# Reordering of the last attention pair's router and rank steps, the softmax and layernorm work around them, and the hand-over into the first shared-expert group

A Trainium2 kernel in raw Bass, reviewed for correctness before it was run.

## The reference

~~~python
import numpy as np
import jax
import jax.numpy as jnp
def _softmax(x, axis=-1):
    return jax.nn.softmax(x, axis=axis)
def _gelu(x):
    return jax.nn.gelu(x, approximate=True)
def _silu(x):
    return jax.nn.silu(x)
def _sigmoid(x):
    return jax.nn.sigmoid(x)
def _layernorm(x, axis=-1, eps=1e-05):
    m = jnp.mean(x, axis=axis, keepdims=True)
    v = jnp.var(x, axis=axis, keepdims=True)
    return (x - m) / jnp.sqrt(v + eps)
def _scatter_add(tgt, idx, src, axis=0):
    return tgt.at[idx].add(src)
def _segment_sum(src, seg, n):
    return jax.ops.segment_sum(src, seg, n)
kernel_name = 'mk_xattn_ffn_d1_seqx_r4_2b2fab'
def setup_inputs(seed: int=0):
    np.random.seed(seed)
    _w = jnp.asarray
    def _rec_inputs():
        import jax
        import jax.numpy as jnp
        _rk = jax.random.key(seed)
        x = -0.0002928 + 1 * jax.random.normal(jax.random.fold_in(_rk, 1), (16, 128, 256), jnp.float32)
        _lenS = 128 - jax.random.randint(jax.random.fold_in(_rk, 7), (16,), 0, max(1, 128 // 4) + 1, jnp.int32)
        _lenS2 = 128 - jax.random.randint(jax.random.fold_in(_rk, 8), (16,), 0, max(1, 128 // 4) + 1, jnp.int32)
        _ctx_1024P = jax.random.normal(jax.random.fold_in(_rk, 11), (16, 16, 256), jnp.float32)
        _ctx_1024c = jax.random.dirichlet(jax.random.fold_in(_rk, 511), 0.3 * jnp.ones((16,), jnp.float32), (16, 128))
        _ctx_1024t = jnp.einsum('bsk,bkd->bsd', _ctx_1024c, _ctx_1024P)
        _ctx_1024t = _ctx_1024t * jax.lax.rsqrt(jnp.mean(jnp.square(_ctx_1024t)) + 1e-12) * 0.953939
        ctx_1024 = -1.39393e-06 + 0.999914 * (_ctx_1024t + 0.3 * jax.random.normal(jax.random.fold_in(_rk, 611), (16, 128, 256), jnp.float32))
        _validS = jnp.arange(128)[None, :] < _lenS[:, None]
        _validS2 = jnp.arange(128)[None, :] < _lenS2[:, None]
        _causal = jnp.tril(jnp.ones((128, 128), dtype=bool))
        mask_Bx1x1xS2_ik0 = jnp.where(jnp.broadcast_to(_validS2[:, None, None, :], (16, 1, 1, 128)), 0, 1).astype(jnp.int32)
        mask_1x1xSxS2_ik0 = jnp.where(jnp.broadcast_to(_validS2[0:1, None, None, :], (1, 1, 128, 128)), 0, 1).astype(jnp.int32)
        return (x, ctx_1024, mask_Bx1x1xS2_ik0, mask_1x1xSxS2_ik0)
    x, ctx_1024, mask_Bx1x1xS2_ik0, mask_1x1xSxS2_ik0 = _rec_inputs()
    def _L0_xattn_setup():
        import jax, jax.numpy as jnp
        import numpy as np
        E, H = (256, 16)
        N, S, T = (2, 512, 512)
        key = jax.random.key(seed)
        ks = jax.random.split(key, 8)
        scale = 1.0 / np.sqrt(E)
        q = jax.random.normal(ks[0], (N, S, E), dtype=jnp.float32)
        k = jax.random.normal(ks[1], (N, T, E), dtype=jnp.float32)
        v = jax.random.normal(ks[2], (N, T, E), dtype=jnp.float32)
        pad_mask = jax.random.randint(ks[3], (N, 1, 1, T), 0, 2, dtype=jnp.int32)
        subsq_mask = jnp.tril(jnp.ones((S, T), dtype=jnp.int32))[None, None]
        Wq = jax.random.normal(ks[4], (E, E), dtype=jnp.float32) * scale
        Wk = jax.random.normal(ks[5], (E, E), dtype=jnp.float32) * scale
        Wv = jax.random.normal(ks[6], (E, E), dtype=jnp.float32) * scale
        bq = jnp.zeros((E,), dtype=jnp.float32)
        bk = jnp.zeros((E,), dtype=jnp.float32)
        bv = jnp.zeros((E,), dtype=jnp.float32)
        return {'query': q, 'key': k, 'value': v, 'pad_mask': pad_mask, 'subsq_mask': subsq_mask, 'Wq': Wq, 'bq': bq, 'Wk': Wk, 'bk': bk, 'Wv': Wv, 'bv': bv}
    _L0_xattn_all = _L0_xattn_setup()
    _L0_xattn_in = {k: v for k, v in _L0_xattn_all.items() if k in ('Wq', 'bq', 'Wk', 'bk', 'Wv', 'bv')}
    del _L0_xattn_all
    def _L0_ffn_setup():
        import jax, jax.numpy as jnp
        import numpy as np
        D = 256
        E = 12
        HS = 2 * D
        HR = 3 * D
        TAU = 1.5
        def _geglu(h):
            a, g = jnp.split(h, 2, axis=-1)
            return a * jax.nn.gelu(g, approximate=False)
        key = jax.random.key(seed)
        ks = jax.random.split(key, 12)
        def xavier(k, shape):
            fan_in, fan_out = (shape[-2], shape[-1])
            lim = jnp.sqrt(6.0 / (fan_in + fan_out))
            return jax.random.uniform(k, shape, jnp.float32, -lim, lim)
        x = jax.random.normal(ks[0], (2, 256, D), jnp.float32)
        Ws1 = xavier(ks[1], (D, 2 * HS))
        bs1 = jnp.zeros((2 * HS,), jnp.float32)
        Ws2 = xavier(ks[2], (HS, D))
        bs2 = jnp.zeros((D,), jnp.float32)
        We1 = xavier(ks[3], (E, D, 2 * HR))
        be1 = jnp.zeros((E, 2 * HR), jnp.float32)
        We2 = xavier(ks[4], (E, HR, D))
        be2 = jnp.zeros((E, D), jnp.float32)
        Wr = xavier(ks[5], (D, E))
        br = jnp.zeros((E,), jnp.float32)
        return {'x': x, 'Ws1': Ws1, 'bs1': bs1, 'Ws2': Ws2, 'bs2': bs2, 'We1': We1, 'be1': be1, 'We2': We2, 'be2': be2, 'Wr': Wr, 'br': br}
    _L0_ffn_all = _L0_ffn_setup()
    _L0_ffn_in = {k: v for k, v in _L0_ffn_all.items() if k in ('Ws1', 'bs1', 'Ws2', 'bs2', 'We1', 'be1', 'We2', 'be2', 'Wr', 'br')}
    del _L0_ffn_all
    return {'x': x, 'ctx_1024': ctx_1024, 'mask_Bx1x1xS2_ik0': mask_Bx1x1xS2_ik0, 'mask_1x1xSxS2_ik0': mask_1x1xSxS2_ik0, 'L0_xattn_Wq': _L0_xattn_in['Wq'], 'L0_xattn_bq': _L0_xattn_in['bq'], 'L0_xattn_Wk': _L0_xattn_in['Wk'], 'L0_xattn_bk': _L0_xattn_in['bk'], 'L0_xattn_Wv': _L0_xattn_in['Wv'], 'L0_xattn_bv': _L0_xattn_in['bv'], 'L0_ffn_Ws1': _L0_ffn_in['Ws1'], 'L0_ffn_bs1': _L0_ffn_in['bs1'], 'L0_ffn_Ws2': _L0_ffn_in['Ws2'], 'L0_ffn_bs2': _L0_ffn_in['bs2'], 'L0_ffn_We1': _L0_ffn_in['We1'], 'L0_ffn_be1': _L0_ffn_in['be1'], 'L0_ffn_We2': _L0_ffn_in['We2'], 'L0_ffn_be2': _L0_ffn_in['be2'], 'L0_ffn_Wr': _L0_ffn_in['Wr'], 'L0_ffn_br': _L0_ffn_in['br']}
def reference(x, ctx_1024, mask_Bx1x1xS2_ik0, mask_1x1xSxS2_ik0, L0_xattn_Wq, L0_xattn_bq, L0_xattn_Wk, L0_xattn_bk, L0_xattn_Wv, L0_xattn_bv, L0_ffn_Ws1, L0_ffn_bs1, L0_ffn_Ws2, L0_ffn_bs2, L0_ffn_We1, L0_ffn_be1, L0_ffn_We2, L0_ffn_be2, L0_ffn_Wr, L0_ffn_br):
    import jax
    import jax.numpy as jnp
    def _L0_xattn_ref(query, key, value, pad_mask, subsq_mask, Wq, bq, Wk, bk, Wv, bv):
        import jax, jax.numpy as jnp
        import numpy as np
        E, H = (256, 16)
        N, S, T = (2, 512, 512)
        n, s, e = query.shape
        t = value.shape[1]
        d = e // H
        q = (query @ Wq.T + bq).reshape(n, s, H, d).transpose(0, 2, 1, 3)
        k = (key @ Wk.T + bk).reshape(n, t, H, d).transpose(0, 2, 1, 3)
        v = (value @ Wv.T + bv).reshape(n, t, H, d).transpose(0, 2, 1, 3)
        att = jnp.einsum('bhsd,bhtd->bhst', q, k) / jnp.sqrt(jnp.float32(d))
        att = jnp.where(pad_mask == 0, jnp.float32(-1000000000.0), att)
        att = jnp.where(subsq_mask == 0, jnp.float32(-1000000000.0), att)
        prob = jax.nn.softmax(att, axis=-1)
        out = jnp.einsum('bhst,bhtd->bhsd', prob, v)
        return out.transpose(0, 2, 1, 3).reshape(n, s, e)
    def _L0_ffn_ref(x, Ws1, bs1, Ws2, bs2, We1, be1, We2, be2, Wr, br):
        import jax, jax.numpy as jnp
        import numpy as np
        D = 256
        E = 12
        HS = 2 * D
        HR = 3 * D
        TAU = 1.5
        def _geglu(h):
            a, g = jnp.split(h, 2, axis=-1)
            return a * jax.nn.gelu(g, approximate=False)
        B, T, Dm = x.shape
        xf = x.reshape(-1, Dm)
        ys = _geglu(xf @ Ws1 + bs1) @ Ws2 + bs2
        logits = (xf @ Wr + br) / TAU
        top_val, top_idx = jax.lax.top_k(logits, 2)
        top_w = jax.nn.softmax(top_val, axis=-1)
        onehot = jax.nn.one_hot(top_idx, E, dtype=x.dtype)
        w = jnp.einsum('nke,nk->ne', onehot, top_w)
        h = jnp.einsum('nd,edh->enh', xf, We1) + be1[:, None, :]
        act = _geglu(h)
        yE = jnp.einsum('enh,ehd->end', act, We2) + be2[:, None, :]
        yr = jnp.einsum('end,ne->nd', yE, w)
        return (ys + yr).reshape(B, T, Dm)
    x = x + _L0_xattn_ref(_layernorm(x, axis=-1), ctx_1024, ctx_1024, mask_Bx1x1xS2_ik0, mask_1x1xSxS2_ik0, L0_xattn_Wq, L0_xattn_bq, L0_xattn_Wk, L0_xattn_bk, L0_xattn_Wv, L0_xattn_bv)
    x = x + _L0_ffn_ref(_layernorm(x, axis=-1), L0_ffn_Ws1, L0_ffn_bs1, L0_ffn_Ws2, L0_ffn_bs2, L0_ffn_We1, L0_ffn_be1, L0_ffn_We2, L0_ffn_be2, L0_ffn_Wr, L0_ffn_br)
    return x
_drawn_inputs = setup_inputs
def setup_inputs(seed=0):
    import zlib
    import numpy as np
    out = dict(_drawn_inputs(seed))
    spreads = {'L0_xattn_bq': (0.0, 0.1),
     'L0_xattn_bk': (0.0, 0.1),
     'L0_xattn_bv': (0.0, 0.1),
     'L0_ffn_bs1': (0.0, 0.1),
     'L0_ffn_bs2': (0.0, 0.1),
     'L0_ffn_be1': (0.0, 0.1),
     'L0_ffn_be2': (0.0, 0.1),
     'L0_ffn_br': (0.0, 0.1)}
    factors = {}
    for name, (base, spread) in spreads.items():
        noise = np.random.default_rng([zlib.crc32(name.encode()), seed]).standard_normal(out[name].shape)
        drawn = base * np.exp(spread * noise) if base else spread * noise
        out[name] = jnp.asarray(drawn.astype(out[name].dtype))
    for name, factor in factors.items():
        out[name] = (out[name] * factor).astype(out[name].dtype)
    return out
~~~

## The kernel before

This version passed the check below.

Parts that the change does not touch are left out, as marked.

~~~python
import concourse.bass as bass
from concourse import mybir
P = 128
B, S, D = 16, 128, 256
H, HD = 16, 16
N = B * S
PAIRS = B // 2
E = 12
HR, HS = 3 * D, 2 * D
KC = D // P
TAU = 1.5
EPS = 1e-5
FILL = -1e30
TILES = N // P
SLOTS = (2 * N + (P - 1) * E + (E - 2)) // P
RING = 3
W1R, W2R = KC * 2 * HR, (HR // P) * D
W1S, W2S = KC * 2 * HS, (HS // P) * D
SLOT_W = 2 * (W1R + W2R)
VW = 2 * HD
ROWS = E + 2
SHARED_ROW, V_ROW = E, E + 1
C_ID, C_UP = 0, P
C_LOQ = 2 * P
C_LOB = C_LOQ + 1
C_ROW = C_LOB + 1
C_RANK = C_ROW + 1
C_SLOT = C_RANK + E
C_STEP = C_SLOT + SLOTS
C_REGION = C_STEP + E - 1
C_ALL = C_REGION + E
REGION = N
REGIONS = E + 1
def build(nc, x_d, ctx_d, pad_d, sub_d, wq_d, wk_d, wv_d, bq_d, bk_d, bias_d, bst_d, tab_d, ws1_d, ws2_d, w1_d,
# ... lines 35 to 37 left out
    ALU, ACT, AX = mybir.AluOpType, mybir.ActivationFunctionType, mybir.AxisListType
    vec, act, pool, pe_ = nc.vector, nc.scalar, nc.gpsimd, nc.tensor
    rows_in = nc.dram_tensor("rows_in", (REGIONS * REGION, D), f32, kind="Internal").ap()
    rows_out = nc.dram_tensor("rows_out", (SLOTS * P, D), f32, kind="Internal").ap()
# ... lines 42 to 188 left out
    ps_s = nc.alloc_psum_tensor("ps_s", [P, 4, 512], f32)
    ps_t = nc.alloc_psum_tensor("ps_t", [P, 2, 512], f32)
    ps_o = nc.alloc_psum_tensor("ps_o", [P, 512], f32)
    ps_x = nc.alloc_psum_tensor("ps_x", [P, 512], f32)
# ... lines 193 to 195 left out
    def sem(name):
        return nc.alloc_semaphore(name)
# ... lines 198 to 203 left out
    bias_cut_done, bias_ready, pmask = map(sem, ("bias_cut_done", "bias_ready", "pmask"))
    scores_ready, shifted, maxed, exp_done, pt_ready, pt_copied, pv_done, normed = map(sem, (
        "scores_ready", "shifted", "maxed", "exp_done", "pt_ready", "pt_copied", "pv_done", "normed"))
    ot_copied, ot_ready = sem("ot_copied"), sem("ot_ready")
    added, idents_ready, setup_ready = sem("added"), sem("idents_ready"), sem("setup_ready")
# ... lines 209 to 230 left out
    y_ready, y_done, shared_bias_in, sel_down_ready = map(sem, (
        "y_ready", "y_done", "shared_bias_in", "sel_down_ready"))
    y_half = sem("y_half")
    xg_ready, xg_hi, xg_lo, chunk_up, gated, hidden, hidden_hi, hidden_lo, down_done, sums_ready, sums_done = map(sem, (
        "xg_ready", "xg_hi", "xg_lo", "chunk_up", "gated", "hidden", "hidden_hi", "hidden_lo",
        "down_done", "sums_ready", "sums_done"))
    raw1_in, raw2_in, conv_hi, converted = map(sem, ("raw1_in", "raw2_in", "conv_hi", "converted"))
    gathered = [sem(f"gathered{t}") for t in range(TILES)]
    combined, stored = sem("combined"), sem("stored")
    PROJ = ["k0", "k1", "q0", "q1", "v"]
    AHEAD = ["cT", "xT"]
    HI = ["k0", "k1", "q0", "q1", "cT", "xT"]
    LAST_HI = 6
    FIRST = ["cT", "k0", "xT", "k1", "q0", "q1", "v"]
    first_bank = [ps_x[:, :], ps_t[:, 1, :]] + [ps_s[:, j, :] for j in range(4)] + [ps_x[:, :]]
    def twice(raw):
        return raw[:, :, :].rearrange("p c (h o d) -> p (c h) o d", o=1, d=HD).broadcast_to([P, KC * H, 2, HD])
    def two_wide(w):
        return w[:, :, :].rearrange("p c (h r d) -> p (c h) r d", r=2, d=HD)
    MASK_A, MASK_STEP = 2, 4
    BATCHES = ((0, 8), (8, 12), (12, 16))
    BATCH_OF = {PAIRS - 2: 0, PAIRS - 1: 1}
    def batch_in(p):
        return BATCH_OF.get(p) if isinstance(p, int) else None
    def order(p, first, last):
        if last:
            return ["n", "r", "l"]
        if first:
            return AHEAD + PROJ + AHEAD
        todo = ["k0", "k1", "q0"] + (["n"] if batch_in(p) is not None else []) + ["q1", "v"]
        return todo + (["r", "l"] if isinstance(p, int) and p == PAIRS - 2 else ["cT", "r", "xT", "l"])
    def base_of(p, first):
        if first:
            return len(FIRST)
        return 9 * p + len(FIRST) + sum(1 for q in BATCH_OF if isinstance(p, int) and q < p) \
            - (2 if isinstance(p, int) and p == PAIRS - 1 else 0)
    def index_of(s, p, first, last, again=False):
        todo = order(p, first, last)
        return base_of(p, first) + (todo.index(s, todo.index(s) + 1) if again else todo.index(s))
    def bank_of(s, p, par, first, last, again=False):
        return index_of(s, p if isinstance(p, int) else par, first, last, again) % 2
    def hi_index(s, p, first, again=False):
        if first:
            return LAST_HI + (AHEAD + ["k0", "k1", "q0", "q1"] + AHEAD).index(s, 3 if again else 0)
        return LAST_HI + 8 + (p - 1) * 6 + HI.index(s)
    def each_pair(eng, body):
        body(0, 0, True, False)
        with eng.Fori(0, (PAIRS - 4) // 2) as i:
            body(i * 2 + 1, 1, False, False)
            body(i * 2 + 2, 0, False, False)
        body(PAIRS - 3, 1, False, False)
        body(PAIRS - 2, 0, False, False)
        body(PAIRS - 1, 1, False, True)
    UNITS = 4 * PAIRS
    PIECES = HR // D
    CHUNKS = HS // P
    FRONT_G = 3
    GROUPS = TILES // 2
    FRONT = 2 * FRONT_G
    BACK_PLACE = E % RING
# ... lines 291 to 294 left out
    FILLS, FILL_ROWS = 8, REGIONS * REGION // (8 * P)
    PAIR_STEPS_END = base_of(PAIRS - 1, False) + len(order(PAIRS - 1, False, True))
    block = nc.Block()
    with block:
        @block.sync
        def _(sp):
# ... lines 301 to 361 left out
            def load_slot(s, par):
                row = row_of(s)
                if not (isinstance(s, int) and s < 2):
                    sp.wait_ge(xt_ready, s - 1)
                sp.dma_start(xrow[:, par, :], rows_in[bass.ds(row, P), :]).then_inc(xrow_in[par], 16)
# ... lines 367 to 386 left out
        def _(pe):
# ... lines 388 to 393 left out
            def step(s, pp, idx, bank, first=False, parts=(0, 1)):
                if not first and 0 in parts:
                    pe.wait_ge(xb_free, idx - 1)
                ps = first_bank[idx] if first else step_bank[bank]
                if s == "xT":
                    pe.wait_ge(xn1_ready, pp + 1)
                    last = transposes(ps, xn1, 2)
# ... lines 401 to 453 left out
            def scores(p, par, b):
                if not (isinstance(p, int) and p == 0 and b == 0):
                    pe.wait_ge(shifted, (p * 2 + b) * 2)
                for j in range(4):
# ... lines 458 to 463 left out
                                              q_st[par][32 * j:32 * j + 32, g, b * P:(b + 1) * P],
                                              k[par][32 * j:32 * j + 32, g, b * P:(b + 1) * P],
                                              start=False, stop=g == 3 and k is k_lo)
                last.then_inc(scores_ready, 1)
            def prob_transposes(batch, j):
                pe.wait_ge(exp_done, batch * 2 + j // 2 + 1)
                if not (isinstance(batch, int) and batch == 0 and j == 0):
                    pe.wait_ge(pt_copied, batch * 4 + j)
                for g in range(4):
                    last = pe_.transpose(ps_t[:, 0, g * P:(g + 1) * P], prob[j // 2][:, j % 2, g, :], ident)
                last.then_inc(pt_ready, 1)
            def values(b, par, batch):
                pe.wait_ge(pt_copied, batch * 4 + 4)
                if not (isinstance(batch, int) and batch == 0):
                    pe.wait_ge(normed, batch)
                for g in range(4):
                    for j in range(4):
                        last = pe_.matmul(ps_o[32 * j:32 * j + VW, g * P:(g + 1) * P], v_sb[par][:, b, 4 * g + j, :],
                                          probT[:, j, g, :], start=True, stop=True)
                        if g == 3:
                            last.then_inc(pv_done, 1)
            def out_transposes(batch):
                pe.wait_ge(ot_copied, batch + 1)
                for g in range(4):
                    last = pe_.transpose(ps_o[:, g * P:(g + 1) * P], outT[:, g * P:(g + 1) * P], ident)
                last.then_inc(ot_ready, 1)
            SPIN = 4
            def spin(n, out=ps_o[:, 0:D]):
                for _ in range(n):
                    pe_.matmul(out, y_row[:, 0, 0:P], y_row[:, 1, :], start=True, stop=True)
            pe.wait_ge(zero_ready, 1)
            spin(3)
            pe.wait_ge(ident_in, 16)
            for k, s in enumerate(FIRST):
                if s == "k0":
                    spin(4)
                    pe.wait_ge(wk_lo, 1)
                    pe.wait_ge(xb_free, FIRST.index("cT") + 1)
                if s == "q0":
                    spin(1)
                    pe.wait_ge(wq_lo, 1)
                    pe.wait_ge(xb_free, FIRST.index("xT") + 1)
                if s == "v":
                    pe.wait_ge(wv_lo, 1)
                    pe.wait_ge(bias_ready, 1)
                step(s, 0, k, None, True)
            pe.wait_ge(idents_ready, 1)
            pe.wait_ge(masks_ready, 1)
            pe.wait_ge(v_ones, 2)
            def pair(p, par, first, last):
                todo = order(p, first, last)
                tail = first or "xT" in todo
                def filler():
                    if last:
                        pe.wait_ge(xb_free, base_of(p, first))
                        spin(SPIN, ps_x[:, 0:D])
                def put(s, parts=(0, 1), again=False):
                    if s not in todo:
                        return
                    idx, bank = index_of(s, p, first, last, again), bank_of(s, p, par, first, last, again)
# ... lines 524 to 527 left out
                    else:
                        step(s, p + (2 if s in AHEAD and (again or not first) else 1), idx, bank, parts=parts)
                if first:
                    pe.wait_ge(xb_free, len(FIRST) - 1)
# ... lines 532 to 537 left out
                if first:
                    put("cT")
                    put("xT")
                    put("k0")
                    put("k1")
                    put("q0")
                else:
# ... lines 545 to 555 left out
                    put("k1", (1,))
                    filler()
                    values(1, 1 - par, prev)
                    put("q0", (0,))
                    filler()
                    out_transposes(prev)
                    put("q0", (1,))
                    if not last:
                        put("n")
                scores(p, par, 1)
                prev = p * 2
                prob_transposes(prev, 0)
                put("q1", (0,))
                filler()
                prob_transposes(prev, 1)
                put("q1", (1,))
                filler()
                prob_transposes(prev, 2)
                put("v", (0,))
                filler()
                prob_transposes(prev, 3)
                put("v", (1,))
                filler()
                values(0, par, prev)
                if tail:
                    put("cT", again=first)
                if last:
                    put("n")
                put("r")
                out_transposes(prev)
                if tail:
                    put("xT", again=first)
                put("l")
            each_pair(pe, pair)
            def weights(place, a, width):
                return ring[:, bass.ds(place, 1), a:a + width].rearrange("p o n -> p (o n)")
            def x_group(g):
                pe.wait_ge(xn2_saved, 16 * (g + 1))
                if g:
                    pe.wait_ge(xg_lo, g)
                if g == FRONT_G:
                    pe.wait_ge(xt_lo, SLOTS)
                for c in range(KC):
                    for b in range(2):
                        a = (2 * g + b) * D + c * P
                        last = pe_.transpose(ps_x[:, (2 * c + b) * P:(2 * c + b + 1) * P], xn2_all[:, a:a + P], ident)
                last.then_inc(xg_ready, 1)
            def chunk_ups(g, c, place):
                if c == 0:
                    pe.wait_ge(xg_lo, g + 1)
                if g == FRONT_G and c < PIECES:
                    pe.wait_ge(hid_done[c], SLOTS)
                elif g == FRONT_G:
                    pe.wait_ge(ht_lo[2], SLOTS)
                elif g:
                    pe.wait_ge(hidden, chunk(g, c) - CHUNKS + 1)
# ... lines 612 to 620 left out
                last.then_inc(chunk_up, 1)
            def chunk_down(g, c, place):
                b = chunk_buf(g, c)
                pe.wait_ge(hidden_lo, chunk(g, c) + 1)
# ... lines 625 to 655 left out
            def hid_transposes(s, i):
                pe.wait_ge(hid_done[i], s + 1)
                if not (isinstance(s, int) and s == 0):
                    pe.wait_ge(ht_lo[i], s)
                for c in range(2):
# ... lines 661 to 671 left out
            def down(s, place):
                for i in range(PIECES):
                    pe.wait_ge(ht_lo[i], s + 1)
                pe.wait_ge(sel_down_ready, s + 1)
                if not (isinstance(s, int) and s == 0):
                    pe.wait_ge(y_done, s)
                for i in range(PIECES):
# ... lines 679 to 694 left out
            def tile(s, place, prev, slot_next=None):
                for i in range(PIECES):
                    hid_transposes(s - 1, i)
                    up(s, i, place)
                if slot_next is not None:
                    x_slot(s + 1, *slot_next)
                else:
                    x_group(FRONT_G)
                down(s - 1, prev)
            def ring_place(s):
                return pe.value_load(tab_ring[0:1, bass.ds(s, 1)], min_val=0, max_val=RING - 1)
            def expert_ready(s):
                need = pe.value_load(tab_need[0:1, bass.ds(s, 1)], min_val=2, max_val=E + 1)
                pe.wait_ge(converted, need)
            SH, RANKS_IN = RING - 1, 1
            TURN = 10
            assert PAIR_STEPS_END % 2 == 0
            prob_transposes(B - 1, 0)
            pe.wait_ge(xb_free, PAIR_STEPS_END - 1)
            x_group(0)
            prob_transposes(B - 1, 1)
            pe.wait_ge(converted, 1)
            pe.wait_ge(shifted, UNITS)
            spin(SPIN, ps_s[:, 3, 0:D])
            prob_transposes(B - 1, 2)
            chunk_ups(0, 0, SH)
            prob_transposes(B - 1, 3)
            chunk_ups(0, 1, SH)
            values(1, 1, B - 1)
            chunk_ups(0, 2, SH)
            out_transposes(B - 1)
            chunk_ups(0, 3, SH)
            router("r", PAIRS - 1, PAIR_STEPS_END, 0)
            chunk_down(0, 0, SH)
            router("l", PAIRS - 1, PAIR_STEPS_END + 1, 1, PAIR_STEPS_END + 1)
            x_group(1)
            chunk_down(0, 1, SH)
            pe.wait_ge(xb_free, PAIR_STEPS_END + 2)
            chunk_down(0, 2, SH)
            for g in range(1, FRONT_G):
                chunk_ups(g, 0, SH)
                chunk_down(g - 1, 3, SH)
                chunk_ups(g, 1, SH)
                chunk_ups(g, 2, SH)
                if g == RANKS_IN:
                    last_ranks()
                if g + 1 < FRONT_G:
                    x_group(g + 1)
                chunk_down(g, 0, SH)
                chunk_ups(g, 3, SH)
                chunk_down(g, 1, SH)
                chunk_down(g, 2, SH)
            pe.wait_ge(tables_ready, 1)
            pe.wait_ge(first_bias_in, 16)
            prev = ring_place(0)
            expert_ready(0)
            x_slot(0, 0, 0)
            chunk_down(FRONT_G - 1, 3, SH)
            for i in range(PIECES):
                up(0, i, prev)
            x_slot(1, 1, 0)
            pe.wait_ge(hidden, chunk(FRONT_G, 0))
            pe.wait_ge(sums_done, FRONT_G)
# ... lines 758 to 782 left out
            for g in range(FRONT_G, GROUPS):
                if g > FRONT_G:
                    chunk_ups(g, 0, BACK_PLACE)
                    chunk_down(g - 1, 3, BACK_PLACE)
                    chunk_ups(g, 1, BACK_PLACE)
                    chunk_ups(g, 2, BACK_PLACE)
                    chunk_down(g, 0, BACK_PLACE)
                if g + 1 < GROUPS:
                    x_group(g + 1)
                chunk_ups(g, 3, BACK_PLACE)
                if g == FRONT_G:
                    chunk_down(g, 0, BACK_PLACE)
                chunk_down(g, 1, BACK_PLACE)
                chunk_down(g, 2, BACK_PLACE)
            chunk_down(GROUPS - 1, 3, BACK_PLACE)
        @block.scalar
        def _(sc):
# ... lines 800 to 805 left out
            def step(s, par, idx, bank, first=False):
                ps = first_bank[idx] if first else step_bank[bank]
                sc.wait_ge(xb_ready, idx + 1)
                if s in ("xT", "cT"):
                    act.activation(aTh[s == "cT"][:, :, :], ps[:, :].rearrange("p (c n) -> p c n", c=KC),
                                   ACT.Identity).then_inc(xb_hi, 1)
# ... lines 812 to 826 left out
            def prob_copy(batch, j):
                sc.wait_ge(pt_ready, batch * 4 + j + 1)
                if not (isinstance(batch, int) and batch == 0):
                    sc.wait_ge(pv_done, batch * 4)
                act.activation(probT[:, j, :, :], ps_t[:, 0, :].rearrange("p (g t) -> p g t", g=4),
                               ACT.Identity).then_inc(pt_copied, 1)
            def out_copy(batch):
                sc.wait_ge(pv_done, batch * 4 + 4)
                act.activation(outT[:, :], ps_o[:, :], ACT.Identity).then_inc(ot_copied, 1)
            def exp(U, n):
                sc.wait_ge(shifted, U + 1)
                act.activation(prob[n % 2][:, :, :, :], prob[n % 2][:, :, :, :], ACT.Exp, scale=1.0 / HD ** 0.5)\
# ... lines 839 to 860 left out
            def pair(p, par, first, last):
                todo = order(p, first, last)
                def put(s, again=False):
                    if s not in todo:
                        return
                    idx, bank = index_of(s, p, first, last, again), bank_of(s, p, par, first, last, again)
# ... lines 867 to 870 left out
                if first:
                    put("cT")
                    put("xT")
                    put("k0")
                    exp(p * 4, 0)
                    put("k1")
                    exp(p * 4 + 1, 1)
                    put("q0")
                    sc.wait_ge(masks_ready, 2)
                else:
                    prev = p * 2 - 1
                    prob_copy(prev, 0)
                    prob_copy(prev, 1)
                    put("k0")
                    prob_copy(prev, 2)
                    prob_copy(prev, 3)
                    put("k1")
                    out_copy(prev)
                    exp(p * 4, 0)
                    exp(p * 4 + 1, 1)
                    put("q0")
                prev = p * 2
                prob_copy(prev, 0)
                prob_copy(prev, 1)
                put("q1")
                prob_copy(prev, 2)
                prob_copy(prev, 3)
                put("v")
                out_copy(prev)
                exp(p * 4 + 2, 2)
                put("cT", first)
                put("r")
                exp(p * 4 + 3, 3)
                put("xT", first)
            each_pair(sc, pair)
            def x_group_hi(g):
                sc.wait_ge(xg_ready, g + 1)
                if g:
                    sc.wait_ge(chunk_up, chunk(g, 0))
                act.activation(xgh[:, :, :], ps_x[:, :].rearrange("p (c n) -> p c n", c=KC), ACT.Identity).then_inc(xg_hi, 1)
            def chunk_gelu(g, c):
                b = chunk_buf(g, c)
                sc.wait_ge(chunk_up, chunk(g, c) + 1)
                if g == FRONT_G and c < PIECES:
                    sc.wait_ge(hid_done[b], SLOTS)
                elif chunk(g, c) >= 3:
                    sc.wait_ge(hidden, chunk(g, c) - 2)
                act.activation(ag[b][:, 1, :], ps_s[:, c, D:2 * D], ACT.Gelu, bias=bst[:, CHUNKS + c:CHUNKS + c + 1])\
                    .then_inc(gated, 1)
            def hidden_high(g, c):
                b = chunk_buf(g, c)
                sc.wait_ge(hidden, chunk(g, c) + 1)
                if g == FRONT_G and c < PIECES:
                    sc.wait_ge(y_ready, SLOTS)
                elif chunk(g, c) >= 3:
                    sc.wait_ge(down_done, chunk(g, c) - 2)
                act.activation(hTh[b][:, :, :], ag[b][:, 0, :].rearrange("p (t n) -> p t n", t=2), ACT.Identity)\
                    .then_inc(hidden_hi, 1)
            def gelu(s, i):
                sc.wait_ge(up_copied[i], s + 1)
# ... lines 931 to 939 left out
            def x_hi(s):
                sc.wait_ge(xt_ready, s + 1)
                if not (isinstance(s, int) and s == 0):
                    sc.wait_ge(up_ready[2], s)
                act.activation(xTh[:, :, :], ps_x[:, 0:D].rearrange("p (c n) -> p c n", c=KC), ACT.Identity)\
                    .then_inc(xt_hi, 1)
            def y_low(s):
                sc.wait_ge(y_ready, s + 1)
                if not (isinstance(s, int) and s == 0):
                    sc.wait_ge(y_done, s)
                act.activation(y_lo[:, :], ps_o[:, D:2 * D], ACT.Identity).then_inc(y_half, 1)
            def pick_down(s):
                if not (isinstance(s, int) and s == 0):
                    sc.wait_ge(y_ready, s)
                act.activation(sel_down[:, :], sel_ind[:, bass.ds(s, 1)].broadcast_to([P, P]), ACT.Identity)\
# ... lines 955 to 1022 left out
        def _(ve):
# ... lines 1024 to 1028 left out
            def ln1_stats(pp):
# ... lines 1030 to 1035 left out
                last.then_inc(ln1_var, 1)
            def ln1_apply(pp):
                ve.wait_ge(ln1_rs, pp + 1)
                for b in range(2):
# ... lines 1040 to 1053 left out
            def step(s, par, idx, hi_idx, bank, first=False):
                ps = first_bank[idx] if first else step_bank[bank]
                if s in HI:
                    ve.wait_ge(xb_hi, hi_idx + 1)
                if s in ("xT", "cT"):
                    a = int(s == "cT")
                    vec.tensor_tensor(aTl[a][:, :, :], ps[:, :].rearrange("p (c n) -> p c n", c=KC),
# ... lines 1061 to 1103 left out
            for k, s in enumerate(FIRST):
                if s == "k0":
                    ln1_apply(0)
                    ve.wait_ge(misc_in, 32)
                if s == "k1":
# ... lines 1109 to 1114 left out
            ln1_stats(1)
            ln1_apply(1)
            def softmax_shift(U, n, batch, between=None):
                u = n % 2
                ve.wait_ge(scores_ready, batch + 1)
                src = ps_s[:, 2 * u:2 * u + 2, :].rearrange("p j (g t) -> p j g t", g=4)
                if not (isinstance(U, int) and U == 0):
                    ve.wait_ge(shifted, U)
                vec.tensor_reduce(nmax[:, :, :], src, AX.X, ALU.max, negate=True).then_inc(maxed, 1)
                if between:
                    between()
                ve.wait_ge(maxed, U + 1)
                if not (isinstance(U, int) and U < 2):
                    ve.wait_ge(pt_ready, 2 * (U - 1))
                vec.tensor_tensor(prob[n % 2][:, :, :, :], src,
                                  nmax[:, :, :].rearrange("p j (g o) -> p j g o", o=1).broadcast_to([P, 2, 4, P]), ALU.add)\
                    .then_inc(shifted, 1)
            def norm(p, b):
# ... lines 1133 to 1136 left out
                vec.tensor_tensor(att[:, :].rearrange("p (h d) -> p h d", d=HD), o[:, :, 0:HD],
                                  rden[:, :].rearrange("p (h o) -> p h o", o=1).broadcast_to([P, H, HD]), ALU.mult)\
                    .then_inc(normed, 1)
            def residual(p, b):
                ve.wait_ge(normed, p * 2 + b + 1)
                xs = x_all[:, bass.ds((p * 2 + b) * D, D)]
                vec.tensor_tensor(xs, xs, att[:, :], ALU.add).then_inc(added, 1)
# ... lines 1144 to 1146 left out
                if b == 1:
# ... lines 1148 to 1151 left out
                    last.then_inc(ln2_var, 1)
            def ln2_apply(q):
                ve.wait_ge(ln2_rs, q + 1)
                if not (isinstance(q, int) and q == 0):
                    ve.wait_ge(xn2_saved, q * 16)
                for b in range(2):
# ... lines 1158 to 1173 left out
            def choose_one(k, batch):
# ... lines 1175 to 1182 left out
                else:
# ... lines 1184 to 1190 left out
                    vec.tensor_tensor(chosen[:, t0:t1, :], pick1[:, t0:t1, :], pick2[:, t0:t1, :], ALU.add)\
                        .then_inc(chosen_ready, 1)
            def choose(k, batch):
                choose_best(k, batch)
                choose_one(k, batch)
# ... lines 1196 to 1215 left out
            def pair(p, par, first, last):
                todo = order(p, first, last)
                further = "xT" in todo
                def put(s, again=False):
                    if s not in todo:
                        return
                    idx, bank = index_of(s, p, first, last, again), bank_of(s, p, par, first, last, again)
                    if s == "n":
                        rank_step(idx, bank, batch_in(p))
                    elif s in ("r", "l"):
                        router(s, p - 1, idx, bank)
                    else:
                        step(s, 1 - par, idx, hi_index(s, p, first, again), bank)
                softmax_shift(p * 4, 0, p * 2, (lambda: put("cT")) if first else None)
                if first:
                    put("xT")
                    ln1_stats(2)
                softmax_shift(p * 4 + 1, 1, p * 2, lambda: put("k0"))
                put("k1")
                if not first:
                    if further:
                        ln1_stats(p + 2)
                    norm(p - 1, 1)
                    residual(p - 1, 1)
                put("q0")
                if not last:
                    put("n")
                if isinstance(p, int) and p == PAIRS - 3:
                    choose(0, 0)
                if last:
                    choose(0, 1)
                    choose(1, 1)
                softmax_shift(p * 4 + 2, 2, p * 2 + 1)
                if not first:
                    ln2_apply(p - 1)
                if isinstance(p, int) and p == PAIRS - 2:
                    ve.wait_ge(xb_free, index_of("n", p, first, last) + 1)
                    row_numbers(0)
                softmax_shift(p * 4 + 3, 3, p * 2 + 1, lambda: put("q1"))
                if further:
                    put("cT", first)
                    ln1_apply(p + 2)
                if last:
                    put("n")
                norm(p, 0)
                if further:
                    put("xT", first)
                residual(p, 0)
                put("l")
                if last:
                    ve.wait_ge(xb_free, index_of("n", p, first, last) + 1)
                    row_numbers(1)
                if first:
                    ve.wait_ge(x_rest_in, 16)
                    ve.wait_ge(router_in, 32)
                if isinstance(p, int) and p == PAIRS - 3:
                    choose(1, 0)
            each_pair(ve, pair)
            wide = [P, SLOTS, E - 1]
            def over_tiles(a):
                return a.rearrange("p (o e) -> p o e", o=1).broadcast_to(wide)
            LAST = len(BATCHES) - 1
            def out_places():
                shape = [P, TILES, E]
                chain(vec.tensor_tensor(pos[:, :, :], pos[:, :, :],
                                        base_e[:, :].rearrange("p (o e) -> p o e", o=1).broadcast_to(shape), ALU.add))
            def out_rows(k):
                pick = (pick1, pick2)[k]
                chain(vec.tensor_tensor(eq_out[:, :, :], pos[:, :, :], pick[:, :, :], ALU.mult))
                chain(vec.tensor_reduce(best[:, :], eq_out[:, :, :], AX.X, ALU.add))
                last = vec.tensor_copy(idx_out[:, k, :], best[:, :])
                if k == 0:
                    chain(last)
                else:
                    last.then_inc(out_rows_ready, 1)
# ... lines 1291 to 1331 left out
            def x_group_lo(g):
                ve.wait_ge(xg_hi, g + 1)
                vec.tensor_tensor(xgl[:, :, :], ps_x[:, :].rearrange("p (c n) -> p c n", c=KC),
                                  xgh[:, :, :].bitcast(f32), ALU.subtract).then_inc(xg_lo, 1)
            def chunk_gate(g, c):
                b = chunk_buf(g, c)
                ve.wait_ge(gated, chunk(g, c) + 1)
# ... lines 1339 to 1355 left out
            def add_bias(s, i, place):
                cols = slice(i * 2 * D, (i + 1) * 2 * D)
                bias = up_bias[:, bass.ds(place, 1), cols].rearrange("p o n -> p (o n)")
                ve.wait_ge(up_ready[i], s + 1)
                if not (isinstance(s, int) and s == 0):
                    ve.wait_ge(ht_ready[i], s)
                vec.tensor_tensor(ag[i][:, :, :].rearrange("p a n -> p (a n)"), ps_s[:, i, :], bias, ALU.add)\
# ... lines 1363 to 1372 left out
                vec.tensor_tensor(xTl[:, :, :], ps_x[:, 0:D].rearrange("p (c n) -> p c n", c=KC),
                                  xTh[:, :, :].bitcast(f32), ALU.subtract).then_inc(xt_lo, 1)
            def y_copy(s, par, turn):
                ve.wait_ge(y_ready, s + 1)
                if not (isinstance(turn, int) and turn == 0):
                    ve.wait_ge(y_out[par], 16 * turn)
                ve.wait_ge(y_half, s + 1)
                vec.tensor_tensor(y_row[:, par, :], ps_o[:, 0:D], y_lo[:, :], ALU.add).then_inc(y_done, 1)
            def tile(s, par, turn, last=False):
                place = ve.value_load(tab_ring[0:1, bass.ds(s, 1)], min_val=0, max_val=RING - 1)
                hid_lo(s - 1, 0)
                add_bias(s, 0, place)
                hid_lo(s - 1, 1)
                gate(s, 0)
                add_bias(s, 1, place)
                hid_lo(s - 1, 2)
                gate(s, 1)
                add_bias(s, 2, place)
                if last:
                    x_group_lo(FRONT_G)
                else:
                    x_lo(s + 1)
                gate(s, 2)
                y_copy(s - 1, par, turn)
            x_group_lo(0)
            ve.wait_ge(shared_bias_in, 16)
            chunk_gate(0, 0)
            norm(PAIRS - 1, 1)
            residual(PAIRS - 1, 1)
            hidden_low(0, 0)
            chunk_gate(0, 1)
            ln2_apply(PAIRS - 1)
            chunk_gate(0, 2)
            hidden_low(0, 1)
            hidden_low(0, 2)
            chunk_gate(0, 3)
            router("l", PAIRS - 1, PAIR_STEPS_END + 1, 1)
            x_group_lo(1)
            hidden_low(0, 3)
            ve.wait_ge(xb_free, PAIR_STEPS_END + 2)
            choose(0, LAST)
            chunk_gate(1, 0)
            choose(1, LAST)
            sums(0)
            hidden_low(1, 0)
            chunk_gate(1, 1)
            chunk_gate(1, 2)
            hidden_low(1, 1)
            last_positions()
            row_numbers(LAST)
            hidden_low(1, 2)
            x_group_lo(2)
            chunk_gate(1, 3)
            hidden_low(1, 3)
            tile_counts()
            chunk_gate(2, 0)
            slot_experts()
            sums(1)
            hidden_low(2, 0)
            slot_places()
            chunk_gate(2, 1)
            slot_starts()
            hidden_low(2, 1)
            tile_tables()
            chunk_gate(2, 2)
            hidden_low(2, 2)
            chunk_gate(2, 3)
            hidden_low(2, 3)
            x_lo(0)
# ... lines 1442 to 1473 left out
            BETWEEN = [t for t in range(TILES - 2) if after_chunk(t) < CHUNKS * (GROUPS - FRONT_G)]
# ... lines 1475 to 1480 left out
            hid_lo(SLOTS - 1, 2)
            chunk_gate(FRONT_G, 0)
            chunk_gate(FRONT_G, 1)
            y_copy(SLOTS - 1, (SLOTS - 1) % 2, (SLOTS - 1) // 2)
            chunk_gate(FRONT_G, 2)
            for g in range(FRONT_G, GROUPS):
                if g == FRONT_G:
                    for c in range(PIECES):
                        hidden_low(g, c)
                else:
                    chunk_gate(g, 0)
                    sums(g - 1)
                    hidden_low(g, 0)
                    combine_behind(g, 0)
                    chunk_gate(g, 1)
                    hidden_low(g, 1)
                    combine_behind(g, 1)
                    chunk_gate(g, 2)
                    hidden_low(g, 2)
                if g + 1 < GROUPS:
                    x_group_lo(g + 1)
                if g > FRONT_G:
                    combine_behind(g, 2)
                chunk_gate(g, 3)
                hidden_low(g, 3)
                combine_behind(g, 3)
# ... lines 1507 to 1510 left out
        def _(gp):
# ... lines 1512 to 1538 left out
            SH, PIECE = RING - 1, 512
# ... lines 1540 to 1566 left out
            gp.wait_ge(shared_in, 32)
            convert(stage1[:, 0:W1S], ring[:, SH, 0:W1S], ring[:, SH, W1S:2 * W1S], 1)
            convert_down(stage2[:, 0:W2S], ring[:, SH, 2 * W1S:2 * W1S + 2 * W2S], 2).then_inc(converted, 1)
            def load_raw1(e):
                gp.dma_start(stage1[:, :].rearrange("p (c n) -> p c n", c=KC),
# ... lines 1572 to 1582 left out
            def pair(p, par, first, last):
                if last:
                    paced_scatters(range(3, 7), (p * 2 - 1) * 4)
                if not first:
                    rstd(ln2_var, ln2_rs, mv2, ve2, rs2, p - 1, pstep2)
                if "xT" in order(p, first, last) and not first:
                    rstd(ln1_var, ln1_rs, mv1, ve1, rs1, p + 2, pstep)
                if isinstance(p, int) and p == PAIRS - 2:
# ... lines 1591 to 1642 left out
            for t in range(8, 12):
                scatter(t)
            gp.wait_ge(normed, B)
            gp.wait_ge(xb_free, PAIR_STEPS_END + 2)
            load_up_bias(0)
# ... lines 1648 to 1680 left out
def kernel(**inputs):
# ... lines 1682 to 1724 left out
    args = [nc.dram_tensor(f"in_{n}", a.shape, mybir.dt.from_np(a.dtype), kind="ExternalInput").ap()
            for n, a in arrays.items()]
    out = nc.dram_tensor("out_0", (N, D), mybir.dt.float32, kind="ExternalOutput").ap()
# ... lines 1728 to 1731 left out
~~~

## The change

The change shortens the critical path at the end of each attention pair and at the seam between attention and the FFN. In the last pair the router transpose goes ahead of the rank step. ScalarE evacuates projection and router banks before it runs the next exponentials, and VectorE applies the next layernorm earlier. In the seam, the last normalisation and residual run before the first gate. The first down-projections are interleaved with the last router steps behind an explicit wait on `normed`. The warm-up matmul count drops from four to one.

~~~diff
--- before.py
+++ after.py
@@ -253,9 +253,9 @@
     def batch_in(p):
         return BATCH_OF.get(p) if isinstance(p, int) else None
     def order(p, first, last):
         if last:
-            return ["n", "r", "l"]
+            return ["r", "n", "l"]
         if first:
             return AHEAD + PROJ + AHEAD
         todo = ["k0", "k1", "q0"] + (["n"] if batch_in(p) is not None else []) + ["q1", "v"]
         return todo + (["r", "l"] if isinstance(p, int) and p == PAIRS - 2 else ["cT", "r", "xT", "l"])
@@ -486,9 +486,9 @@
                 pe.wait_ge(ot_copied, batch + 1)
                 for g in range(4):
                     last = pe_.transpose(ps_o[:, g * P:(g + 1) * P], outT[:, g * P:(g + 1) * P], ident)
                 last.then_inc(ot_ready, 1)
-            SPIN = 4
+            SPIN = 1
             def spin(n, out=ps_o[:, 0:D]):
                 for _ in range(n):
                     pe_.matmul(out, y_row[:, 0, 0:P], y_row[:, 1, :], start=True, stop=True)
             pe.wait_ge(zero_ready, 1)
@@ -578,12 +578,12 @@
                 filler()
                 values(0, par, prev)
                 if tail:
                     put("cT", again=first)
+                put("r")
+                out_transposes(prev)
                 if last:
                     put("n")
-                put("r")
-                out_transposes(prev)
                 if tail:
                     put("xT", again=first)
                 put("l")
             each_pair(pe, pair)
@@ -723,13 +723,14 @@
             values(1, 1, B - 1)
             chunk_ups(0, 2, SH)
             out_transposes(B - 1)
             chunk_ups(0, 3, SH)
+            pe.wait_ge(normed, B)
+            chunk_down(0, 0, SH)
             router("r", PAIRS - 1, PAIR_STEPS_END, 0)
-            chunk_down(0, 0, SH)
+            chunk_down(0, 1, SH)
             router("l", PAIRS - 1, PAIR_STEPS_END + 1, 1, PAIR_STEPS_END + 1)
             x_group(1)
-            chunk_down(0, 1, SH)
             pe.wait_ge(xb_free, PAIR_STEPS_END + 2)
             chunk_down(0, 2, SH)
             for g in range(1, FRONT_G):
                 chunk_ups(g, 0, SH)
@@ -896,13 +897,13 @@
                 prob_copy(prev, 2)
                 prob_copy(prev, 3)
                 put("v")
                 out_copy(prev)
-                exp(p * 4 + 2, 2)
                 put("cT", first)
                 put("r")
+                exp(p * 4 + 2, 2)
+                put("xT", first)
                 exp(p * 4 + 3, 3)
-                put("xT", first)
             each_pair(sc, pair)
             def x_group_hi(g):
                 sc.wait_ge(xg_ready, g + 1)
                 if g:
@@ -1243,25 +1244,28 @@
                 if isinstance(p, int) and p == PAIRS - 3:
                     choose(0, 0)
                 if last:
                     choose(0, 1)
-                    choose(1, 1)
                 softmax_shift(p * 4 + 2, 2, p * 2 + 1)
-                if not first:
+                if not first and not last:
                     ln2_apply(p - 1)
+                if further:
+                    ln1_apply(p + 2)
                 if isinstance(p, int) and p == PAIRS - 2:
                     ve.wait_ge(xb_free, index_of("n", p, first, last) + 1)
                     row_numbers(0)
                 softmax_shift(p * 4 + 3, 3, p * 2 + 1, lambda: put("q1"))
                 if further:
                     put("cT", first)
-                    ln1_apply(p + 2)
                 if last:
-                    put("n")
+                    ln2_apply(p - 1)
+                    choose(1, 1)
                 norm(p, 0)
                 if further:
                     put("xT", first)
                 residual(p, 0)
+                if last:
+                    put("n")
                 put("l")
                 if last:
                     ve.wait_ge(xb_free, index_of("n", p, first, last) + 1)
                     row_numbers(1)
@@ -1395,11 +1399,11 @@
                 gate(s, 2)
                 y_copy(s - 1, par, turn)
             x_group_lo(0)
             ve.wait_ge(shared_bias_in, 16)
-            chunk_gate(0, 0)
             norm(PAIRS - 1, 1)
             residual(PAIRS - 1, 1)
+            chunk_gate(0, 0)
             hidden_low(0, 0)
             chunk_gate(0, 1)
             ln2_apply(PAIRS - 1)
             chunk_gate(0, 2)
~~~

## The check

The check is the build for the chip, then a run in the instruction-level simulator with its race detector on. The run must end, and the outputs must be finite and agree with the reference within bounds. The ways it can end:

A. it passes
B. a data race: two accesses to the same memory (SBUF, PSUM or DRAM) that nothing orders, a PSUM bank conflict among them
C. a semaphore race: a wait that different increments can meet, or an increment or clear that is not ordered with a wait and can change what the wait sees
D. deadlock or hang: instructions wait on each other for ever, whether the build finds the cycle, the simulator stops, or the run times out
E. NaN or inf turns up in an output or on the way
F. wrong values: finite, but they differ from the reference by more than the check allows
G. a read of memory that was never written or still holds another tile's data, or an access out of bounds
H. the build refuses the kernel: no space, an operand or instruction that the hardware rules do not allow, or a check of the builder such as low-precision accumulation
I. the chip stops the program with an error

## The review, before the run

**Step numbering, last pair.** `base_of(7)` is 63+7+1-2 = 69. The old steps were n=69, r=70, l=71. The new ones are r=69 (bank 1), n=70 (bank 0), l=71 (bank 1). `PAIR_STEPS_END` stays 72 and the assert holds. All engines use `index_of`/`bank_of`, so banks agree.

**Order of `xb_free` increments (least trusted).** This semaphore has two producers in the pair loop. VectorE handles `n` and `l` and the low halves of the HI steps. ScalarE handles `v` and `r`, since VectorE never calls `put("r")`. PE runs two steps deep: a step other than `l` waits only for `xb_free >= idx - 1`. A count therefore names a step only if the frees are totally ordered.

- Old order: l(6) on VectorE, n on VectorE, r on ScalarE, then l. If the hidden ScalarE code waits for earlier frees before freeing `r`, as `cT` then `r` already needs, this is ordered.
- New order: `r` (ScalarE) is followed directly by `n` (VectorE). PE may issue `n` once `xb_free` is 69, which does not include `r`.
- VectorE reaches `n` through `choose(1, 1)`, `norm(7, 0)` and `residual(7, 0)`. `norm` needs `out_transposes(14)`, which needs `out_copy(14)`. ScalarE runs `out_copy(14)` before `put("r")`, so none of this implies that `r` was evacuated.
- `l` needs r's result. If its wait is `index_of("r") + 1`, that is now 70, equal to `idx - 1`. The 70th increment can come from `r` or from `n`. If `n` came first, PE would read an unwritten router transpose and overwrite bank 1 under ScalarE.

In practice `r` should finish first, so the values would probably be right. Nothing visible orders the two increments, and the diff adds no wait. It would be safe if the hidden `rank_step` waits for `xb_free >= idx`, or if `l` waits for 71.

**Later waits on that count.** `row_numbers(1)` and `x_group(0)` both wait for 71. VectorE frees `n` before `l`, so 71 always includes `n`, and reuse of `ps_x` is covered.

**`ps_o` at the seam.** `chunk_down(0, 0)` now precedes the router step that used to imply `norm(7, 1)`. `pe.wait_ge(normed, B)` replaces that: 16 norms, one increment each. Safe.

**Hangs.**
- Last pair: ScalarE's `r` needs `ln2_apply(6)`, now after `softmax_shift(31)`. That needs `pt_ready` 60, from batch 14's transposes, and not `exp(30)`. No cycle.
- Regular pairs: `exp(4p+2)` behind `r` is not needed by `softmax_shift(4p+3)`. Safe.
- Seam: the unchanged VectorE order puts `hidden_low(0, 0)` before `ln2_apply(7)`, so ScalarE must already run `hidden_high(0, 0)` before the final `r`. `chunk_down(0, 0)` before that router is fine.
- Two hidden ScalarE orders could deadlock: `hidden_high(0, 0)` before `out_copy(15)`, or `x_group_hi(1)` before `hidden_high(0, 1)`. Both look unlikely, because VectorE's order mirrors the opposite.

**`xn1` reuse.** `ln1_apply(p+2)` moves earlier, but VectorE has already consumed the previous `xT`. In pair 0 that is the first `put("xT")`. Its `ln1_rs` input needs the earlier `ln1_stats`. Safe.

**`prob` reuse.** The `pt_ready` waits before each shift are unchanged. `exp_done` still counts in order. Safe.

**`choose(1, 1)`.** It reads logits of pairs 4 and 5, finished by step 68. PE's `n` follows it through `chosen_ready`, as far as the visible code shows. Safe.

**`ln2` buffers.** `ln2_apply(6)` still precedes `residual(7, 0)`. Safe.

**Spins.** `filler()` waits for 69 and every call precedes `put("r")`. One spin only changes timing.

**Numerics, shapes, space.** No operand shape, dtype or allocation changes.

A 0.37, B 0.06, C 0.45, D 0.08, E 0.01, F 0.01, G 0.01, H 0.005, I 0.005.

Forecast: C.

## The result

The version failed with a semaphore race.

~~~text
SemaphoreRace: DVE (I-7022) increments semaphore 143:xb_free from 70 to 71 and is not ordered after PE (I-2170)'s wait for it >= 70, which can be met by Activation (I-5947) (incremented it to 70) and also by this update: on hardware the wait may pass after either.
~~~

## The repair

A later version passed the same check. Against the failing version:

~~~diff
--- before.py
+++ after.py
@@ -1207,18 +1207,19 @@
                 if k == 0:
                     chain(last)
                 else:
                     last.then_inc(rows_ready, 1)
             def row_numbers(batch):
                 row_number(0, batch)
                 row_number(1, batch)
             def rank_step(idx, bank, batch):
                 ve.wait_ge(xb_ready, idx + 1)
+                ve.wait_ge(xb_free, idx)
                 positions(step_bank[bank], batch).then_inc(xb_free, 1)
             def pair(p, par, first, last):
                 todo = order(p, first, last)
                 further = "xT" in todo
                 def put(s, again=False):
                     if s not in todo:
                         return
                     idx, bank = index_of(s, p, first, last, again), bank_of(s, p, par, first, last, again)
                     if s == "n":
~~~

## Why

**The counter.** `xb_free` counts freed step banks and has two producers. VectorE frees most steps and ScalarE frees some, `r` among them. A wait for a count stands for "all steps below this number are free" only if no later step's increment can come before one of theirs.

**The numbers.** For the last pair `base_of(7)` is 63 + 7 + 1 - 2 = 69. The change turns `["n", "r", "l"]` into `["r", "n", "l"]`, so `r` is 69, `n` is 70 and `l` is 71. Once steps 0 to 68 are free the count is 69. ScalarE's free of `r` should make 70 and VectorE's free of `n` should make 71. Step `l` reuses the bank of `r` (69 and 71 are both odd). The usual depth-two wait for `l`, `idx - 1`, is 70, the count in the PE wait that the tool names.

**Why the 70th increment is not fixed.** VectorE's rank step, as the repair's context lines show it, is `ve.wait_ge(xb_ready, idx + 1)` followed by `positions(step_bank[bank], batch).then_inc(xb_free, 1)`. That waits for PE to have written `n`. By the same depth-two rule PE may issue `n` at `xb_free >= 69`, which says nothing of `r`.

No other visible path fills the gap. `norm(7, 0)` leads back to `out_copy`, which ScalarE runs before `put("r")`.

Other VectorE steps that follow a ScalarE free are covered. `cT` and `xT` wait for `xb_hi`, which ScalarE raises for them after its `put("v")` and `put("r")`. `l`, as far as the printed calls show, needs the result of `r`. `n` is not in `HI` and needs neither.

So in the simulator ScalarE raised the count to 70 and VectorE to 71, but the opposite order is allowed. PE's wait for 70 can then be met by `n` while `r` is still in its bank. That is the message: "on hardware the wait may pass after either."

**Why the earlier version passed.** There `n` was 69 and `r` was 70. If `l` waits for `r`'s number plus one, as the arguments of `router("l", PAIRS - 1, PAIR_STEPS_END + 1, 1, PAIR_STEPS_END + 1)` suggest, the wait was for 71 and needed both increments. An ordering wait in ScalarE's code would explain it too. The router bodies are left out, so this is not settled.

**The repair.** One line in `rank_step`, `ve.wait_ge(xb_free, idx)`, does all of it. For the last pair VectorE now waits for 70 before it reads and frees `n`. At that point its own frees of `n` and `l` are still to come, so only `r` can supply the 70th increment. VectorE's increment to 71 can no longer be the one that meets PE's wait.

This is a cure: the order of the two increments becomes real, not merely declared. It makes no cycle, because PE issues `r` before `out_transposes(14)` and `n`, and ScalarE frees `r` without needing `n`.

In pair 6, `n` is step 61 + 3 = 64. VectorE has itself just freed `q0`, step 63, and earlier ScalarE frees come ahead of it through `xb_hi` or the router's own dependence. The wait should add nothing there.

**What does not matter.** `SPIN`, the moved `exp` calls, the earlier `ln1_apply`, `choose(1, 1)` and the seam reordering all remain, by the repair's diff, in the version that passed. The fault lies in the new place of `n` after `r`. The message does not say which source line PE's wait comes from; step `l` is the only visible step whose wait would be for 70.

## On a chip

It could do harm on a chip: if VectorE finished `n` before ScalarE finished `r`, PE could start `l` in the bank ScalarE still reads and use a result of `r` not yet written. The Trainium skill's page "PSUM — Partial Sum Buffer" says a TensorE write meeting a ScalarE read in one bank and quadrant raises an error and mostly corrupts the read. This rests on that page, on the bank numbers and on `l` using what ScalarE copies out for `r`; PE issues `r` well before `n`, the simulator run had ScalarE first, and no chip run is shown.

## The review in hindsight

The review was right. The deciding step was to ask which engine supplies each increment and then set the number against the wait: "that is now 70, equal to `idx - 1`. The 70th increment can come from `r` or from `n`." It backed this by following `norm(7, 0)` to `out_copy(14)` and noting that ScalarE runs that before `put("r")`, so the attention chain does not order the frees.

It also named the condition that would make the kernel safe, "if the hidden `rank_step` waits for `xb_free >= idx`", and the repair adds that very wait.

One thing would have sharpened it. It gave 0.37 to a pass, and named the hidden `rank_step` and the wait of `l` as what could make the kernel safe. The visible `HI` list shows what sets `n` apart: `xT` after `r` is tied to ScalarE by `xb_hi`, and `n` is not in that list. That contrast shows how `xT` is kept behind `r` in pairs 1 to 5 and makes a gap at the new position likelier; how ScalarE's own frees are kept behind VectorE's is in code left out.

## What to carry to other kernels

When steps that share one counting semaphore are reordered, list for each step the engine that increments it, and look at every neighbouring pair with different engines. A wait for count k stands for the first k steps only if no later step's increment can arrive before one of theirs. Where the data gives no such order, an explicit wait on the count before the later step's increment, as the repair gives `rank_step`, is one way to make it. An order that held through a data chain for one neighbour need not hold for the step that takes its place.
